# A change to a kernel

A Trainium2 kernel in Tile for eight cores. Each change is traced through the code before it is run; then its result is given, and at the end why.

## The inputs

From the reference program:

~~~python
kernel_name = 'mk_flamingo_gated_d1_seqx_r2_091c78'
~~~

The reference program's inputs, by name, type and shape, before any split over the cores:

~~~text
x: bfloat16 [16, 256, 512]
ctx_1024: bfloat16 [16, 256, 512]
g_xattn: bfloat16 [1]
g_ffn: bfloat16 [1]
L0_xattn_Wq: bfloat16 [512, 512]
L0_xattn_Wk: bfloat16 [512, 512]
L0_xattn_Wv: bfloat16 [512, 512]
L0_xattn_Wo: bfloat16 [512, 512]
L0_xattn_bo: bfloat16 [512]
L0_ffn_router_w: bfloat16 [512, 8]
L0_ffn_w_gate: bfloat16 [8, 512, 256]
L0_ffn_w_up: bfloat16 [8, 512, 256]
L0_ffn_w_down: bfloat16 [8, 256, 512]
L0_ffn_ws_gate: bfloat16 [512, 512]
L0_ffn_ws_up: bfloat16 [512, 512]
L0_ffn_ws_down: bfloat16 [512, 512]
~~~

## The kernel

This version passes the check below.

~~~python
from concourse import mybir, bass
from concourse.libnrt import PhysicalAddress, get_dma_mask_from_physical, logical_to_physical_core_id
from concourse.masks import make_identity
BF = mybir.dt.bfloat16
F32 = mybir.dt.float32
AF = mybir.ActivationFunctionType
ALU = mybir.AluOpType
AX = mybir.AxisListType
SCALE = float(1.0 / (32.0 ** 0.5))
NEG = -1.0e30
def input_shard_spec():
    cores = ("core_a", "core_b", "hbm")
    return {"x": (cores, None, None), "ctx_1024": (cores, None, None)}
def kernel(tc, ins, outs):
    nc = tc.nc
    x, ctx, out = ins["x"], ins["ctx_1024"], outs[0]
    from contextlib import ExitStack
    with ExitStack() as st:
        sb = st.enter_context(tc.sbuf_pool(name="sb", bufs=1))
        wk = st.enter_context(tc.sbuf_pool(name="wk", bufs=2))
        ps = st.enter_context(tc.psum_pool(name="ps", bufs=1))
        def bank(dtype=F32, shape=None, tag="m", bufs=2, name="m"):
            return ps.tile(shape or [128, 512], dtype, tag=tag, bufs=bufs, name=name)
        every = []
        PE = mybir.EngineType.PE
        warm = sb.tile([128, 512], BF, name="warm")
        nc.vector.memset(warm[:], 0.0)
        half = sb.tile([128, 4], F32, name="half")
        nc.vector.memset(half[:], -0.5)
        tdum = sb.tile([128, 1], F32, name="tdum")
        nc.scalar.activation(out=tdum[:], in_=half[:, 0:1], func=AF.Exp)
        ident = sb.tile([128, 128], BF, name="ident")
        make_identity(nc, ident[:])
        maskU = sb.tile([128, 2, 128], BF, name="maskU")
        nc.gpsimd.memset(maskU[:], 0.0)
        nc.gpsimd.affine_select(
            out=maskU[:], in_=maskU[:], pattern=[[0, 2], [-1, 128]], compare_op=ALU.is_ge,
            fill=NEG, base=0, channel_multiplier=1,
        )
        xs = sb.tile([128, 4, 512], BF, name="xs")
        cT = [sb.tile([128, 4, 256], BF, name=f"cT{b}") for b in range(2)]
        xv = x.rearrange("b (t p) d -> p (b t) d", p=128)
        wkq = sb.tile([128, 8, 512], BF, name="wkq", tag="big0")
        wvo = sb.tile([128, 8, 512], BF, name="wvo", tag="big1")
        wT = {"k": wkq[:, 0:4, :], "q": wkq[:, 4:8, :], "v": wvo[:, 0:4, :], "o": wvo[:, 4:8, :]}
        wraw = {"q": sb.tile([128, 4, 512], BF, name="wraw", tag="cw0")[:]}
        gx = sb.tile([128, 2], BF, name="gx")
        bo = sb.tile([128, 512], BF, name="bo")
        rw = sb.tile([128, 4, 8], BF, name="rw")
        wsg = sb.tile([128, 4, 512], BF, name="wsg")
        wsu = sb.tile([128, 4, 512], BF, name="wsu")
        wsd = sb.tile([128, 4, 512], BF, name="wsd")
        cflat = ctx.rearrange("b t d -> (b t) d")
        qv = ins["L0_xattn_Wq"].rearrange("(a p) d -> p a d", p=128)
        nc.sync.dma_start(out=xs[:, 0, :], in_=xv[:, 0, :])
        nc.scalar.dma_start(out=xs[:, 1, :], in_=xv[:, 1, :])
        nc.sync.dma_start_transpose(out=wT["k"][:, :, 0:256], in_=ins["L0_xattn_Wk"][0:256, :])
        nc.sync.dma_start_transpose(out=cT[0][:], in_=cflat[0:256, :])
        nc.scalar.dma_start(out=wraw["q"][:, 0:2, :], in_=qv[:, 0:2, :])
        nc.sync.dma_start_transpose(out=wT["k"][:, :, 256:512], in_=ins["L0_xattn_Wk"][256:512, :])
        nc.scalar.dma_start(out=wraw["q"][:, 2:4, :], in_=qv[:, 2:4, :])
        nc.sync.dma_start_transpose(out=wT["v"], in_=ins["L0_xattn_Wv"][:, :])
        nc.scalar.dma_start(out=xs[:, 2:4, :], in_=xv[:, 2:4, :])
        nc.sync.dma_start_transpose(out=cT[1][:], in_=cflat[256:512, :])
        nc.sync.dma_start_transpose(out=wT["o"], in_=ins["L0_xattn_Wo"][:, :])
        nc.gpsimd.dma_start(out=gx[:, 0:1], in_=ins["g_xattn"].rearrange("(a o) -> a o", a=1).broadcast_to([128, 1]))
        nc.gpsimd.dma_start(out=gx[:, 1:2], in_=ins["g_ffn"].rearrange("(a o) -> a o", a=1).broadcast_to([128, 1]))
        nc.gpsimd.dma_start(out=rw[:], in_=ins["L0_ffn_router_w"].rearrange("(a p) e -> p a e", p=128))
        nc.gpsimd.dma_start(out=bo[:], in_=ins["L0_xattn_bo"].rearrange("(a o) -> a o", a=1).broadcast_to([128, 512]))
        nc.sync.dma_start(out=wsg[:], in_=ins["L0_ffn_ws_gate"].rearrange("(a p) f -> p a f", p=128))
        nc.sync.dma_start(out=wsu[:], in_=ins["L0_ffn_ws_up"].rearrange("(a p) f -> p a f", p=128))
        wg, wu, wd = [], [], []
        for e in range(8):
            g = sb.tile([128, 4, 256], BF, name=f"wg{e}")
            u = sb.tile([128, 4, 256], BF, name=f"wu{e}")
            wg.append(g)
            wu.append(u)
        def load_gu():
            for e in range(8):
                nc.sync.dma_start(out=wg[e][:], in_=ins["L0_ffn_w_gate"][e].rearrange("(a p) f -> p a f", p=128))
                yield 1
                nc.sync.dma_start(out=wu[e][:], in_=ins["L0_ffn_w_up"][e].rearrange("(a p) f -> p a f", p=128))
                yield 1
        gu_loads = load_gu()
        for _ in range(4):
            next(gu_loads)
        for e in range(0, 8, 2):
            wd.append(sb.tile([128, 2, 2, 512], BF, name=f"wd{e}"))
        def load_down():
            nc.gpsimd.dma_start(out=wsd[:], in_=ins["L0_ffn_ws_down"].rearrange("(a p) f -> p a f", p=128))
            for e2 in range(4):
                nc.gpsimd.dma_start(
                    out=wd[e2][:], in_=ins["L0_ffn_w_down"][2 * e2 : 2 * e2 + 2].rearrange("e (a p) d -> p e a d", p=128)
                )
        def evac(out_ap, in_ap, eng):
            if eng == "a":
                nc.scalar.copy(out=out_ap, in_=in_ap)
            else:
                nc.vector.tensor_copy(out=out_ap, in_=in_ap)
        def ln_stats(src, nt, name):
            mv = sb.tile([128, nt, 2], F32, name=f"mv{name}")
            for t in range(nt):
                bs = wk.tile([128, 6], F32, name="bs")
                nc.vector.bn_stats(out=bs[:], in_=src[:, t, :])
                nc.vector.bn_aggr(out=mv[:, t, :], in_=bs[:])
            rs = sb.tile([128, nt], F32, name=f"rs{name}")
            nc.vector.tensor_scalar(out=rs[:], in0=mv[:, :, 1], scalar1=1e-5, scalar2=None, op0=ALU.add)
            nc.gpsimd.tensor_tensor(out=rs[:], in0=rs[:], in1=half[:, 0:nt], op=ALU.pow)
            return mv, rs
        def ln_norm(src, nt, st_, dst):
            mv, rs = st_
            for t in range(nt):
                nc.vector.tensor_scalar(
                    out=dst[:, t, :], in0=src[:, t, :], scalar1=mv[:, t, 0:1], scalar2=rs[:, t : t + 1],
                    op0=ALU.subtract, op1=ALU.mult,
                )
        def transpose_tok(src, dst, eng, tag="m"):
            pt = bank(BF, [128, 4, 256], tag=tag)
            for kd in range(4):
                for t in range(2):
                    nc.tensor.transpose(pt[:, kd, t * 128 : (t + 1) * 128], src[:, t, kd * 128 : (kd + 1) * 128], ident[:])
            for q in range(2):
                evac(dst[q] if isinstance(dst[q], bass.AP) else dst[q][:], pt[:, 2 * q : 2 * q + 2, :], eng[q])
        def transpose_w(n, half_, tag, eng):
            pt = bank(BF, [128, 4, 256], tag=tag)
            for kd in range(4):
                for o in range(2):
                    nc.tensor.transpose(
                        pt[:, kd, o * 128 : (o + 1) * 128], wraw[n][:, 2 * half_ + o, kd * 128 : (kd + 1) * 128], ident[:]
                    )
            dst = wT[n][:, :, half_ * 256 : (half_ + 1) * 256]
            if eng == "b":
                evac(dst[:, 0:2, :], pt[:, 0:2, :], "v")
                evac(dst[:, 2:4, :], pt[:, 2:4, :], "a")
            else:
                evac(dst, pt[:], eng)
            yield 530
        xT = [[sb.tile([128, 2, 256], BF, name=f"xT{b}_{q}") for q in range(2)] for b in range(2)]
        heads = {}
        vA = [sb.tile([128, 2, 16, 33], BF, name=f"vA{b}") for b in range(2)]
        xn = sb.tile([128, 4, 512], BF, name="xn", tag="cw1")
        for b in range(2):
            nc.gpsimd.memset(vA[b][:, :, :, 32:33], 1.0)
        def proj_T(n, b, hp, eng, tag="m", split=False):
            n_og = 1 if split else 2
            for g0 in range(2 * hp, 2 * hp + 2, n_og):
                p = bank(F32, [128, n_og, 256], tag=tag)
                dst = sb.tile([128, n_og, 256], BF, name=f"{n}T{b}_{g0}")
                for o2 in range(n_og):
                    og = g0 + o2
                    for kd in range(4):
                        nc.tensor.matmul(
                            p[:, o2, :], lhsT=wT[n][:, kd, og * 128 : (og + 1) * 128],
                            rhs=cT[b][:, kd, :] if n == "k" else xT[b][kd // 2][:, kd % 2, :],
                            start=(kd == 0), stop=(kd == 3),
                        )
                    heads[n, b, og] = dst[:, o2, :]
                    if o2 < n_og - 1:
                        yield 525
                if n == "k":
                    evac(dst[:], p[:], eng)
                elif eng == "a":
                    nc.scalar.mul(out=dst[:], in_=p[:], mul=SCALE)
                else:
                    nc.vector.tensor_scalar(out=dst[:], in0=p[:], scalar1=SCALE, scalar2=None, op0=ALU.mult)
                yield 525
        def proj_v(b, t, eng, tag="m", h0=0, nh=16):
            p = bank(F32, [128, nh * 32], tag=tag)
            for kd in range(4):
                nc.tensor.matmul(
                    p[:], lhsT=cT[b][:, kd, t * 128 : (t + 1) * 128], rhs=wT["v"][:, kd, h0 * 32 : (h0 + nh) * 32],
                    start=(kd == 0), stop=(kd == 3),
                )
                if kd == 1:
                    yield 33 * nh
            evac(vA[b][:, t, h0 : h0 + nh, 0:32], p[:].rearrange("p (h d) -> p h d", h=nh), eng)
            yield 33 * nh
        def run(g):
            for _ in g:
                pass
        ysb = [sb.tile([128, 2, 512], BF, name=f"ysb{b}") for b in range(2)]
        def att_S(u):
            b, og, hf = u["id"]
            rs = (2 * hf, 2 * hf + 1)
            S = ps.tile([128, 2, 512], F32, tag="s", bufs=2, name="s")
            for i, r in enumerate(rs):
                nc.tensor.matmul(
                    S[:, i, :].rearrange("p (a k) -> p a k", a=4)[:, 0:3:2, :], lhsT=ident[:], rhs=maskU[:],
                    start=True, stop=False, skip_group_check=True,
                )
            for i, r in enumerate(rs):
                sl = slice(32 * r, 32 * r + 32)
                nc.tensor.matmul(
                    S[:, i, 0:128], lhsT=heads["q", b, og][sl, 0:128], rhs=heads["k", b, og][sl, 0:128],
                    start=False, stop=True, tile_position=(32 * r, 0), skip_group_check=True,
                )
            for i, r in enumerate(rs):
                sl = slice(32 * r, 32 * r + 32)
                nc.tensor.matmul(
                    S[:, i, 128:384], lhsT=heads["q", b, og][sl, 128:256], rhs=heads["k", b, og][sl, 0:256],
                    start=False, stop=True, tile_position=(32 * r, 0), skip_group_check=True,
                )
            m0 = wk.tile([128, 2], F32, name="m0", bufs=3)
            m1 = wk.tile([128, 2], F32, name="m1", bufs=3)
            nc.vector.tensor_reduce(out=m0[:], in_=S[:, :, 0:128], axis=AX.X, op=ALU.max, negate=True)
            nc.vector.tensor_reduce(out=m1[:], in_=S[:, :, 128:384], axis=AX.X, op=ALU.max, negate=True)
            E_ = wk.tile([128, 2, 384], BF, name="E_", bufs=4)
            for i in range(2):
                nc.scalar.activation(out=E_[:, i, 0:128], in_=S[:, i, 0:128], func=AF.Exp, bias=m0[:, i : i + 1])
            for i in range(2):
                nc.scalar.activation(out=E_[:, i, 128:384], in_=S[:, i, 128:384], func=AF.Exp, bias=m1[:, i : i + 1])
            u["E"] = E_
        def att_T(u, eng):
            u["P"] = wk.tile([128, 2, 384], BF, name="P", bufs=4)
            if eng == "dma":
                nc.sync.dma_start_transpose(
                    out=u["P"][:].rearrange("p h (c q) -> p (h c) q", c=3), in_=u["E"][:].rearrange("p h k -> p (h k)")
                )
                return
            pp = bank(BF, [128, 2, 384], tag="a")
            for i in range(2):
                for k3 in range(3):
                    nc.tensor.transpose(pp[:, i, k3 * 128 : (k3 + 1) * 128], u["E"][:, i, k3 * 128 : (k3 + 1) * 128], ident[:])
            evac(u["P"][:], pp[:], eng)
        def att_V(u):
            b, og, hf = u["id"]
            P = u["P"]
            Y = bank(F32, [128, 2, 2, 33], tag="a")
            for i in range(2):
                h = og * 4 + 2 * hf + i
                nc.tensor.matmul(Y[:, 0, i, :], lhsT=P[:, i, 0:128], rhs=vA[b][:, 0, h, :], start=True, stop=True)
                nc.tensor.matmul(Y[:, 1, i, :], lhsT=P[:, i, 128:256], rhs=vA[b][:, 0, h, :], start=True, stop=False)
                nc.tensor.matmul(Y[:, 1, i, :], lhsT=P[:, i, 256:384], rhs=vA[b][:, 1, h, :], start=False, stop=True)
            rc = wk.tile([128, 2, 2, 1], F32, name="rc", bufs=3)
            nc.vector.reciprocal(out=rc[:], in_=Y[:, :, :, 32:33])
            nc.vector.tensor_tensor(
                out=ysb[b][:, :, (og * 4 + 2 * hf) * 32 : (og * 4 + 2 * hf + 2) * 32].rearrange("p a (h d) -> p a h d", h=2),
                in0=Y[:, :, :, 0:32], in1=rc[:].broadcast_to([128, 2, 2, 32]), op=ALU.mult,
            )
        tg = sb.tile([128, 2], F32, name="tg")
        xb = sb.tile([128, 4, 512], F32, name="xb", tag="big2")
        tgbo = sb.tile([128, 512], F32, name="tgbo")
        yT = [sb.tile([128, 4, 256], BF, name=f"yT{b}") for b in range(2)]
        x2 = [sb.tile([128, 2, 512], F32, name=f"x2_{b}") for b in range(2)]
        x2n = [sb.tile([128, 2, 512], BF, name=f"x2n{b}") for b in range(2)]
        x2T = [sb.tile([128, 4, 256], BF, name=f"x2T{b}") for b in range(2)]
        wbc = [None, None]
        def post_steps(b):
            keep = {}
            def flip(src, dst):
                if b == 0:
                    transpose_tok(src, [dst[:, 0:2, :], dst[:, 2:4, :]], "aa" if dst is yT[b] else "vv", tag="m")
                else:
                    for t in range(2):
                        nc.sync.dma_start_transpose(out=dst[:, :, t * 128 : (t + 1) * 128], in_=src[:, t, :])
            def s0():
                flip(ysb[b], yT[b])
            def s1(t):
                p = bank(tag="ma"[b])
                for kd in range(4):
                    nc.tensor.matmul(
                        p[:], lhsT=yT[b][:, kd, t * 128 : (t + 1) * 128], rhs=wT["o"][:, kd, :],
                        start=(kd == 0), stop=(kd == 3),
                    )
                nc.vector.scalar_tensor_tensor(
                    out=x2[b][:, t, :], in0=p[:], scalar=tg[:, 0:1], in1=xb[:, 2 * b + t, :], op0=ALU.mult, op1=ALU.add
                )
                if t == 1:
                    keep["ln"] = ln_stats(x2[b], 2, f"f{b}")
            def s1b():
                ln_norm(x2[b], 2, keep["ln"], x2n[b])
            def s2():
                flip(x2n[b], x2T[b])
            wts = sb.tile([128, 2, 8], BF, name=f"wts{b}")
            def s3():
                lp = bank(F32, [128, 2, 8], tag="a")
                for t in range(2):
                    for kd in range(4):
                        nc.tensor.matmul(
                            lp[:, t, :], lhsT=x2T[b][:, kd, t * 128 : (t + 1) * 128], rhs=rw[:, kd, :],
                            start=(kd == 0), stop=(kd == 3),
                        )
                lg = sb.tile([128, 2, 8], F32, name=f"lg{b}")
                nc.vector.tensor_copy(out=lg[:], in_=lp[:])
                srt = sb.tile([128, 2, 8], F32, name=f"srt{b}")
                ew = sb.tile([128, 2, 8], F32, name=f"ew{b}")
                sm = sb.tile([128, 2], F32, name=f"sm{b}")
                for t in range(2):
                    nc.vector.max(out=srt[:, t, :], in_=lg[:, t, :])
                nm = sb.tile([128, 2], F32, name=f"nm{b}")
                nc.vector.tensor_scalar(out=nm[:], in0=srt[:, :, 0], scalar1=-1.0, scalar2=None, op0=ALU.mult)
                for t in range(2):
                    nc.scalar.activation(
                        out=ew[:, t, :], in_=lg[:, t, :], func=AF.Exp, bias=nm[:, t : t + 1], accum_out=sm[:, t : t + 1]
                    )
                keep.update(lg=lg, srt=srt, ew=ew, sm=sm)
            def s3b():
                lg, srt, ew, sm = keep["lg"], keep["srt"], keep["ew"], keep["sm"]
                rsm = sb.tile([128, 2], F32, name=f"rsm{b}")
                nc.vector.reciprocal(out=rsm[:], in_=sm[:])
                for t in range(2):
                    nc.vector.scalar_tensor_tensor(
                        out=ew[:, t, :], in0=lg[:, t, :], scalar=srt[:, t, 5:6], in1=ew[:, t, :], op0=ALU.is_ge, op1=ALU.mult
                    )
                    nc.vector.tensor_scalar(
                        out=wts[:, t, :], in0=ew[:, t, :], scalar1=rsm[:, t : t + 1], scalar2=None, op0=ALU.mult
                    )
                wbc[b] = sb.tile([128, 8, 256], BF, name=f"wbc{b}", tag=f"cw{b}")
            def s4(ep):
                p = bank(F32, [128, 2, 256], tag="a")
                for e2 in range(2):
                    for t in range(2):
                        nc.tensor.matmul(
                            p[:, e2, t * 128 : (t + 1) * 128],
                            lhsT=wts[:, t, ep * 2 + e2 : ep * 2 + e2 + 1].broadcast_to([128, 128]), rhs=ident[:],
                            start=True, stop=True,
                        )
                evac(wbc[b][:, ep * 2 : ep * 2 + 2, :], p[:], "va"[ep % 2])
            return s0, s1, s1b, s2, s3, s3b, s4
        hs = [sb.tile([128, 20, 256], BF, name=f"hs{b}", tag=f"big{3 + b}") for b in range(2)]
        def glu(b, k, tanh, own, pool_scale):
            wg_, wu_, f0, dst, e = (wsg, wsu, 256 * k, 2 * k, None) if k < 2 else (wg[k - 2], wu[k - 2], 0, 2 * k, k - 2)
            if own:
                g = bank(F32, [128, 2, 256])[:]
                u = bank(F32, [128, 2, 256])[:]
            else:
                gu = ps.tile([128, 2, 2, 256], F32, tag="s", bufs=2, name="s")
                g, u = gu[:, 0], gu[:, 1]
            def mm(w_, o, ft):
                fs = slice(f0 + ft * 128, f0 + (ft + 1) * 128)
                for kd in range(4):
                    nc.tensor.matmul(o[:, ft, :], lhsT=w_[:, kd, fs], rhs=x2T[b][:, kd, :], start=(kd == 0), stop=(kd == 3))
            s = wk.tile([128, 2, 256], BF, name="s_act", bufs=3)
            def act():
                if tanh:
                    th = wk.tile([128, 2, 256], F32, name="th", bufs=2)
                    nc.scalar.activation(out=th[:], in_=g, func=AF.Tanh, scale=0.5)
                    return th
                nc.scalar.activation(out=s[:], in_=g, func=AF.Silu)
            mm(wg_, g, 0)
            yield 525
            mm(wg_, g, 1)
            if own:
                th = act()
            yield 525
            mm(wu_, u, 0)
            yield 525
            mm(wu_, u, 1)
            if not own:
                th = act()
            if tanh:
                nc.vector.scalar_tensor_tensor(out=s[:], in0=th[:], scalar=1.0, in1=g, op0=ALU.add, op1=ALU.mult)
            sc = 0.5
            h = hs[b][:, dst : dst + 2, :] if e is None else wk.tile([128, 2, 256], BF, name="h", bufs=3)[:]
            if tanh:
                nc.vector.scalar_tensor_tensor(out=h, in0=u, scalar=sc, in1=s[:], op0=ALU.mult, op1=ALU.mult)
            else:
                nc.vector.tensor_tensor(out=h, in0=u, in1=s[:], op=ALU.mult)
            if e is not None:
                for ft in range(2):
                    (nc.gpsimd if pool_scale else nc.vector).tensor_tensor(
                        out=hs[b][:, dst + ft, :], in0=h[:, ft, :], in1=wbc[b][:, e, :], op=ALU.mult
                    )
            yield 525
        oc = [sb.tile([128, 512 if i < 3 else 256], BF, name=f"oc{i}") for i in range(5)]
        every.extend(sb.tile([128, 7, 512], BF, name=f"ev{c}", tag=f"big{c}") for c in range(3))
        PIECES = ((0, 0, 0, 512), (0, 1, 0, 512), (1, 0, 0, 512), (1, 1, 0, 256), (1, 1, 256, 256))
        def down(k):
            b, t, c0, n = PIECES[k]
            p = bank(F32, [128, n])
            ts_ = slice(t * 128, (t + 1) * 128)
            for j in range(20):
                rhs = wsd[:, j, c0 : c0 + n] if j < 4 else wd[(j - 4) // 4][:, (j - 4) // 2 % 2, (j - 4) % 2, c0 : c0 + n]
                nc.tensor.matmul(p[:], lhsT=hs[b][:, j, ts_], rhs=rhs, start=(j == 0), stop=(j == 19))
                if j % 2 == 1 and j < 19:
                    yield n
            nc.vector.scalar_tensor_tensor(
                out=oc[k][:], in0=p[:], scalar=tg[:, 1:2], in1=x2[b][:, t, c0 : c0 + n], op0=ALU.mult, op1=ALU.add
            )
            yield n
        def chain(*gs):
            for g in gs:
                yield from g
        def call(f, *a):
            f(*a)
            yield 500
        def pump(g, ns):
            while ns > 0:
                got = next(g, None)
                if got is None:
                    return
                ns -= got
        ET = mybir.EngineType
        mctx = tc.manual_schedule(engines={ET.PE, ET.DVE, ET.Activation, ET.Pool})
        mctx.__enter__()
        def heat(n):
            wps = bank(tag="a")
            for _ in range(n):
                nc.tensor.matmul(wps[:], lhsT=warm[:, 0:128], rhs=warm[:], start=True, stop=True)
        heat(10)
        ln0 = ln_stats(xs[:, 0:2, :], 2, "1a")
        run(transpose_w("q", 0, "m", "a"))
        ln_norm(xs[:, 0:2, :], 2, ln0, xn[:, 0:2, :])
        transpose_tok(xn[:, 0:2, :], xT[0], "vv", tag="m")
        heat(2)
        run(proj_T("k", 0, 0, "a", tag="a"))
        run(proj_T("q", 0, 0, "v", split=True))
        units = [{"id": (b, og, hf)} for b in range(2) for og in range(4) for hf in range(2)]
        att_S(units[0])
        run(transpose_w("q", 1, "a", "a"))
        run(proj_T("k", 0, 1, "a"))
        run(proj_v(0, 0, "a"))
        ln1 = ln_stats(xs[:, 2:4, :], 2, "1b")
        nc.scalar.activation(out=tg[:], in_=gx[:], func=AF.Tanh)
        mctx.__exit__(None, None, None)
        mctx = tc.manual_schedule(engines={ET.PE, ET.Pool, ET.SP})
        mctx.__enter__()
        att_S(units[1])
        run(proj_v(0, 1, "a"))
        fill = chain(
            proj_T("q", 0, 1, "v"), proj_T("k", 1, 0, "a"), call(transpose_tok, xn[:, 2:4, :], xT[1], "vv"),
            proj_T("q", 1, 0, "a"),
        )
        fill2 = chain(proj_v(1, 0, "a"), proj_v(1, 1, "a"), proj_T("k", 1, 1, "a"), proj_T("q", 1, 1, "a"))
        p0 = post_steps(0)
        p1 = post_steps(1)
        moe0 = chain(*[glu(0, k, True, k < 4, True) for k in range(10)])
        BY_PE = (0, 1, 7)
        for i in range(18):
            if i == 6:
                run(fill)
            if i == 10:
                run(fill2)
            if i < 16:
                att_T(units[i], "va"[i % 2] if i in BY_PE else "dma")
            if 4 <= i < 16:
                next(gu_loads, None)
            if i == 2:
                ln_norm(xs[:, 2:4, :], 2, ln1, xn[:, 2:4, :])
            if i + 2 < 16:
                att_S(units[i + 2])
            if i < 6:
                pump(fill, 350)
            elif i in (8, 9):
                pump(fill2, 1050)
            elif i >= 12:
                pump(moe0, 700)
            if i - 1 in BY_PE and i != 8:
                att_V(units[i - 1])
            if i >= 2 and i - 2 not in BY_PE:
                att_V(units[i - 2])
            if i == 0:
                nc.gpsimd.tensor_scalar(out=tgbo[:], in0=bo[:], scalar1=tg[:, 0:1], scalar2=None, op0=ALU.mult)
                for t in range(4):
                    nc.gpsimd.tensor_tensor(out=xb[:, t, :], in0=xs[:, t, :], in1=tgbo[:], op=ALU.add)
            if i < 6:
                pump(fill, 350)
            elif i == 6:
                pump(fill2, 1050)
            elif i == 7:
                pump(fill2, 1050)
                att_V(units[7])
            elif i == 8:
                p0[0]()
            elif i == 9:
                p0[1](0)
                p0[1](1)
            elif i == 10:
                heat(7)
                p0[2]()
            elif i == 11:
                p0[3]()
            elif i == 12:
                p0[4]()
                pump(moe0, 700)
            elif i == 13:
                p0[5]()
                pump(moe0, 700)
            elif i in (14, 15):
                p0[6](2 * (i - 14))
                pump(moe0, 350)
                p0[6](2 * (i - 14) + 1)
                pump(moe0, 350)
            else:
                pump(moe0, 700)
        p1[0]()
        load_down()
        pump(moe0, 4200)
        p1[1](0)
        p1[1](1)
        rest = chain(moe0, down(0), down(1))
        pump(rest, 5200)
        p1[2]()
        p1[3]()
        pump(rest, 4200)
        p1[4]()
        pump(rest, 1050)
        p1[5]()
        pump(rest, 1050)
        for ep in range(4):
            p1[6](ep)
            pump(rest, 500)
        run(rest)
        moe1 = chain(*[glu(1, k, False, False, False) for k in range(10)])
        ov = out.rearrange("(r b) (t p) d -> b t p r d", b=2, t=2)
        every.extend(sb.tile([128, 7, 256], BF, name=f"ev{c}") for c in (3, 4))
        with tc.collective(replica_groups=[list(range(8))], shared_outs=[e[:] for e in every], sems=4) as cc:
            def phys(arm, rank):
                first = arm.logical - arm.logical % 8
                return logical_to_physical_core_id(first + rank, arm.node_id_4, trn_type="TRN2")
            def piece(k, r0, r1):
                b, t, c0, n = PIECES[k]
                return ov[b, t][:, r0:r1, c0 : c0 + n]
            def ship(sem, ks):
                for k in ks:
                    nc.scalar.dma_start(out=piece(k, 0, 1), in_=oc[k][:])
                dsts = [every[k][:] for k in ks]
                for arm in tc.SwitchCoreId([ET.Pool, ET.SP], n=256):
                    rank = arm.logical % 8
                    root = phys(arm, 0)
                    if rank == 0:
                        cc.wait_entry_barrier(synchronizes=dsts)
                        total = sum(
                            bin(get_dma_mask_from_physical(phys(arm, r), root)).count("1") for r in range(1, 8)
                        )
                        cc.wait_inc(cc.sems[sem], total * len(ks), acquire=dsts)
                        for k in ks:
                            nc.sync.dma_start(out=piece(k, 1, 8), in_=every[k][:])
                    else:
                        pa = PhysicalAddress.from_phys(root, node_id=arm.node_id_4)
                        for k in ks:
                            cc.remote_dma(
                                every[k][:, rank - 1, :], oc[k][:], remote_sem=cc.sems[sem],
                                pid=pa.pnc, routing_id=pa.rid,
                                dma_engine_mask=get_dma_mask_from_physical(int(arm.pa.phys), root),
                            )
            pump(moe1, 4200)
            ship(0, [0, 1])
            run(moe1)
            run(down(2))
            ship(1, [2])
            run(down(3))
            ship(2, [3])
            run(down(4))
            ship(3, [4])
        mctx.__exit__(None, None, None)
~~~

## The check

Each version is built for the chip and then run in the instruction-level simulator with its race detector on. The run must end, and the outputs must be finite and agree with the reference within bounds. A version can fail by a data race, a semaphore race, a deadlock, NaN or inf, wrong values, a read of memory that it has not written, or a refusal by the build. The simulator fills memory that was never written with NaN and refuses most reads of bytes that still belong to an earlier tile. Tile gives a tile its slot at its first write; tiles of one tag take their slots in the order in which the code first writes them, while other ready work may be reordered; a deadlock over slots is found when the kernel is built. The race detector takes semaphore waits and drains, with what follows from them, as order. Queue order serves between TensorE's matmuls and transposes, except in the row-tile case below; on another engine it does not order a compute instruction's write after an earlier compute instruction's read, whatever the distance. It also counts as data races, when nothing orders them, two engines on one PSUM bank and 32-partition quadrant, reads included; two matmuls from different row tiles of one tiling mode into one bank and quadrant; and two Pool instructions in which different Q7 cores both read or both write the same 16 partitions, the cores being counted from each operand's start partition. A wait on an engine's compute instruction covers its earlier compute instructions. Most reads of SBUF or PSUM bytes last written under another tensor's name are refused, padding included.

## Change 1, to the kernel above

~~~diff
--- before.py
+++ after.py
@@ -407,19 +407,17 @@
         run(proj_T("q", 0, 0, "v", split=True))
         units = [{"id": (b, og, hf)} for b in range(2) for og in range(4) for hf in range(2)]
         att_S(units[0])
+        att_S(units[1])
         run(transpose_w("q", 1, "a", "a"))
         run(proj_T("k", 0, 1, "a"))
-        run(proj_v(0, 0, "a"))
         ln1 = ln_stats(xs[:, 2:4, :], 2, "1b")
-        nc.scalar.activation(out=tg[:], in_=gx[:], func=AF.Tanh)
         mctx.__exit__(None, None, None)
         mctx = tc.manual_schedule(engines={ET.PE, ET.Pool, ET.SP})
         mctx.__enter__()
-        att_S(units[1])
-        run(proj_v(0, 1, "a"))
+        nc.scalar.activation(out=tg[:], in_=gx[:], func=AF.Tanh)
         fill = chain(
-            proj_T("q", 0, 1, "v"), proj_T("k", 1, 0, "a"), call(transpose_tok, xn[:, 2:4, :], xT[1], "vv"),
-            proj_T("q", 1, 0, "a"),
+            proj_v(0, 0, "a"), proj_v(0, 1, "a"), proj_T("q", 0, 1, "v"), proj_T("k", 1, 0, "a"),
+            call(transpose_tok, xn[:, 2:4, :], xT[1], "vv"), proj_T("q", 1, 0, "a"),
         )
         fill2 = chain(proj_v(1, 0, "a"), proj_v(1, 1, "a"), proj_T("k", 1, 1, "a"), proj_T("q", 1, 1, "a"))
         p0 = post_steps(0)
@@ -439,7 +437,9 @@
                 ln_norm(xs[:, 2:4, :], 2, ln1, xn[:, 2:4, :])
             if i + 2 < 16:
                 att_S(units[i + 2])
-            if i < 6:
+            if i < 2:
+                pump(fill, 1050)
+            elif i < 6:
                 pump(fill, 350)
             elif i in (8, 9):
                 pump(fill2, 1050)
@@ -453,7 +453,11 @@
                 nc.gpsimd.tensor_scalar(out=tgbo[:], in0=bo[:], scalar1=tg[:, 0:1], scalar2=None, op0=ALU.mult)
                 for t in range(4):
                     nc.gpsimd.tensor_tensor(out=xb[:, t, :], in0=xs[:, t, :], in1=tgbo[:], op=ALU.add)
-            if i < 6:
+            if i == 0:
+                pass
+            elif i == 1:
+                pump(fill, 1050)
+            elif 1 < i < 6:
                 pump(fill, 350)
             elif i == 6:
                 pump(fill2, 1050)
~~~

### Trace

1. The diff, hunk by hunk.
 - Section one: `att_S(units[1])` moves up to directly behind `att_S(units[0])`. It touches tag `s` (2 slots of 2 banks), `m0`, `m1`, `E_`.
 - `run(proj_v(0, 0, "a"))` leaves section one and `run(proj_v(0, 1, "a"))` leaves section two. Both go to the head of `fill`. They touch tag `m` and `vA[0]`.
 - The Tanh that writes `tg` moves across the boundary between the two `manual_schedule` blocks. ScalarE is listed in the first and not in the second.
 - First pump of the loop: 1050 for i = 0, 1, then 350 up to i = 5.
 - Second pump: nothing at i = 0, 1050 at i = 1, 350 for i = 2 to 5.

2. Early `att_S(units[1])`. Its id is (0, 0, 1), so it reads `heads["q", 0, 0]` and `heads["k", 0, 0]`, rows 64 to 127. `run(proj_T("k", 0, 0, "a", tag="a"))` gives k for og 0 and 1, and `proj_T("q", 0, 0, "v", split=True)` gives q for og 0 and 1, both run to the end earlier. Those q columns are 0 to 255, which `transpose_w("q", 0, ...)` filled, so the later half-1 transpose is not needed. The operands exist.

3. Slots for it. Units 0 and 1 take the two `s` slots; `E_` has 4 buffers, `m0` and `m1` have 3. No third `s` tile is first written in section one. Could two row tiles meet in one bank? Inside a unit, `S[:, 0, :]` and `S[:, 1, :]` are 512 fp32 each, so one bank per row tile; unit 1 has another slot, hence other banks. Unit 2 reuses unit 0's slot only after the Exps have read it. Closed by `bufs=2` with two banks per slot.

4. Could the fixed orders of section one lock? PE goes S0, S1, q half 1, k(0,1). DVE goes the q copies, reductions of unit 0, reductions of unit 1, then `ln_stats` on `xs[:, 2:4, :]`. ScalarE goes Exps of 0, Exps of 1, copy of q half 1, copy of k(0,1). Exps of 1 need S1 and its reductions; neither needs anything later on PE or ScalarE. The q half-1 transpose takes tag `a`, whose earlier users are the heat banks and k(0,0), all evacuated before. The k(0,1) bank is tag `m`, after the two split q banks that DVE copies before any reduction. Every wait points backwards in these lists.

5. Yields in `fill`. `proj_v` yields 33 * 16 = 528 twice, the second after `evac`. `proj_T` unsplit yields 525 after og 0, then 525 after its evacuation. The list is v(0,0): 2, v(0,1): 2, q(0,1): 2, k(1,0): 2, transpose call: 1 of 500, q(1,0): 2.

6. Trip i = 0. `att_T(units[0], "v")`, then `att_S(units[2])` with id (0, 1, 0), og 1, available from step 2. Pump 1050: 1050 - 528 = 522, then -6, so v(0,0) is complete with its copy into `vA[0][:, 0, :, 0:32]`. No `att_V`: i - 1 = -1 is not in `BY_PE`, and i < 2. The second pump passes.

7. Trip i = 1. `att_T(units[1], "a")`, `att_S(units[3])` (og 1). Pump 1050 finishes v(0,1) with its copy. Only then does `att_V(units[0])` run, because 0 is in `BY_PE`. It reads `vA[0][:, 0, h, :]` and `vA[0][:, 1, h, :]`, columns 0 to 32; columns 0 to 31 come from the two copies, column 32 from the Pool memset. Was the read possibly emitted ahead of the v(0,1) write? No, the first pump stands above the `att_V` lines.

8. Second pump of i = 1: 1050 - 525 - 525 = 0, so q(0,1) is issued whole, its DVE scale included. Trip i = 2 then issues `att_S(units[4])`, id (0, 2, 0), before any pump. It needs `heads["q", 0, 2]`, just set, and `heads["k", 0, 2]`, set by the `run(proj_T("k", 0, 1, "a"))` still in section one. The budget is exactly enough: the loop stops at ns = 0 after the evacuation. No missing dictionary key and no unwritten read.

9. Trips 2 to 5. At i = 2 `ln_norm` writes `xn[:, 2:4, :]` above the pumps; the pumps give k(1,0) in two halves. At i = 3 come the transpose call, which reads that `xn`, and the first half of q(1,0). At i = 4 its second half follows; the rest returns None. At i = 6 `run(fill)` has nothing left, and `att_S(units[8])`, id (1, 0, 0), finds q and k of batch 1. Order is kept.

10. Tag `m` across a split generator. At i = 2 the k(1,0) bank stays open across `att_V(units[1])`, which takes tag `a`. At i = 3 q(1,0) opens after the transpose call and closes at i = 4; no other generator takes `m` between. With two `m` slots, each earlier tile's copy depends only on matmuls already issued. At i = 1 PE waits for ScalarE's v(0,1) copy before `att_V`, and that copy waits only for earlier PE work. No slot cycle appears.

11. The moved Tanh. `tg` is read by Pool at i = 0 for `tgbo`, then by DVE in `s1` and `down`; the write is above all of these in the code, so the tracked dependency orders them. ScalarE is free in section two, so this instruction and the `proj_v` copies may be reordered among ready work, but data dependencies stay. `gx` was loaded far earlier. The Trainium skill puts tanh and exp in one table set, so no new function set appears either.

12. PSUM banks. DVE reads S of unit 1 with its reductions, then ScalarE reads the same bank with Exp; the bias `m0`, `m1` makes each Exp follow its own reduction. Exp on columns 0 to 127 needs only `m0`, while the `m1` reduction reads the same bank. The language's bank tracking serialises any two engines in one bank of a tensor, and the DVE list puts both reductions first in code order. No collision is opened.

13. Batch 1 and the tail. `fill2` still yields v(1,0) at i = 6, v(1,1) at 7, k(1,1) at 8, q(1,1) at 9, with `run(fill2)` at 10 before unit 12. In the second conditional, i = 0 takes `pass` and i >= 6 reaches the old branches. Collectives, semaphores and tile shapes are untouched.

14. Weighing. The riskiest new access is `att_V(units[0])` reading `vA[0]` at i = 1, closed by the first `pump(fill, 1050)` finishing v(0,1). Next is unit 4's q operand, closed by the second pump reaching exactly 0. No fault was found; what remains is some unseen scheduling effect over slots. The forecast is a pass.

Verdict before the run: it passes the check (chance of passing: 90 in 100).

### Result

The version passed the check.

## Why change 1 passed

A near version read memory that it had not written, or went out of bounds:

~~~text
concourse.bass_interp.WorkerFailure: Worker process crashed during simulation: 1 (exit code 1), 2 (exit code 1), 3 (exit code 1), 4 (exit code 1), 5 (exit code 1), 6 (exit code 1), 7 (exit code 1), 8 (exit code 1)
Worker 1 raised RuntimeError: Attempt to read data for sbuf tensor x2T0_192 (id: 61) accessed memory that's uninitialized
(The other workers' errors are in this exception's `raised`, and on stderr.)
~~~

From that version to this one:

~~~diff
--- before.py
+++ after.py
@@ -454,5 +454,7 @@
                 for t in range(4):
                     nc.gpsimd.tensor_tensor(out=xb[:, t, :], in0=xs[:, t, :], in1=tgbo[:], op=ALU.add)
-            if i == 1:
+            if i == 0:
+                pass
+            elif i == 1:
                 pump(fill, 1050)
             elif 1 < i < 6:
~~~

The edit splits the old `if i < 6:` in the second half of the loop, and that conditional ends in `else:` with `pump(moe0, 700)`. Any trip left without a branch of its own falls into that `else`. Trip 0 is meant to pump nothing, and `if i == 0:` with `pass` gives it a branch.

The near version lacked those lines. With `if i == 1:` and `elif 1 < i < 6:`, i = 0 matches nothing and reaches `pump(moe0, 700)`. The generator starts `glu(0, 0, ...)`, whose `mm(wg_, g, 0)` and `mm(wg_, g, 1)` take `rhs=x2T[b][:, kd, :]` with b = 0. `x2T[0]` is written only by `flip(x2n[b], x2T[b])`, run as `p0[3]()` at i = 11. The message names `x2T0_192` as uninitialized, which fits: the deciding rule, from the check and the message, is that a matmul's read of unwritten bytes in its `rhs` fails. With the branch restored, `moe0` is first pumped at i = 12, after that write.

The other new orders also hold. Two pumps of 1050 finish both `proj_v` calls of batch 0 before `att_V(units[0])`, and a third issues both q groups before `att_S(units[4])` needs them.

On a chip. No chip run of this version is shown, and a pass in the simulator leaves that open.

The trace in hindsight. The forecast was right. Step 13 decided the near fault's place with "i = 0 takes `pass`", but it never said that the alternative is `pump(moe0, 700)` reading `x2T[0]`; step 14 ranked the `vA[0]` read as riskiest instead. Steps 5 to 9 recount correctly: 1050 - 528 - 528 = -6 and 1050 - 525 - 525 = 0.

Step 4 is false in "all evacuated before": `heat` never copies its banks out, so those tiles are released after their matmuls with no reader; the conclusion stands. The result settles the remaining doubt about slots at the build, and about orders for the simulator only.

To carry over. When a branch in a loop's `if`/`elif` chain is narrowed, run each trip that it no longer takes through to the final `else`, and check that whatever is issued there has operands already written at that trip.
